# A change to a kernel

A Trainium2 kernel in Tile. Each change is traced through the code before it is run; then its result is given, and at the end why.

## The inputs

From the reference program:

~~~python
kernel_name = 'mk_gnn_preln_d1_gnn_r8_bad59f'
def setup_inputs(seed: int=0):
    np.random.seed(seed)
    _w = jnp.asarray
    def _rec_inputs():
        import jax
        import jax.numpy as jnp
        _gk = jax.random.key(seed)
        x = -0.0003713 + 1 * jax.random.normal(jax.random.fold_in(_gk, 1), (12500, 256), jnp.float32)
        src = jax.random.randint(jax.random.fold_in(_gk, 2), (200000,), 0, 12500, jnp.int32)
        dst = jnp.minimum((12500 * jax.random.uniform(jax.random.fold_in(_gk, 3), (200000,)) ** 2.0).astype(jnp.int32), 99999)
        _o = jnp.argsort(dst, stable=True)
        src = src[_o]
        dst = dst[_o]
        return (x, src, dst)
    x, src, dst = _rec_inputs()
    def _L0_gnn_setup():
        import jax, jax.numpy as jnp
        import numpy as np
        N, HID, HEADS = (6250, 256, 8)
        D = HID // HEADS
        E = 100000
        def _gnn_layer(x, edge_index, Wq, bq, Wk, bk, Wv, bv, Wskip, bskip, gamma, beta):
            n = x.shape[0]
            src, dst = (edge_index[0], edge_index[1])
            q = (x @ Wq + bq).reshape(n, HEADS, D)
            k = (x @ Wk + bk).reshape(n, HEADS, D)
            v = (x @ Wv + bv).reshape(n, HEADS, D)
            logits = jnp.einsum('ehd,ehd->eh', q[dst], k[src]) / jnp.sqrt(jnp.float32(D))
            seg_max = jax.ops.segment_max(logits, dst, num_segments=n)
            expv = jnp.exp(logits - seg_max[dst])
            denom = jax.ops.segment_sum(expv, dst, num_segments=n)
            attn = expv / denom[dst]
            agg = jax.ops.segment_sum(attn[:, :, None] * v[src], dst, num_segments=n)
            out = agg.reshape(n, HID) + (x @ Wskip + bskip)
            h = jax.nn.gelu(out, approximate=False)
            y = x + h
            mu = jnp.mean(y, axis=-1, keepdims=True)
            var = jnp.var(y, axis=-1, keepdims=True)
            return (y - mu) / jnp.sqrt(var + 1e-05) * gamma + beta
        key = jax.random.key(seed)
        ks = jax.random.split(key, 12)
        s = 0.02
        x = jax.random.normal(ks[0], (N, HID), dtype=jnp.float32)
        edge_index = jax.random.randint(ks[1], (2, E), 0, N, dtype=jnp.int64)
        Wq = jax.random.normal(ks[2], (HID, HID), dtype=jnp.float32) * s
        bq = jnp.zeros((HID,), dtype=jnp.float32)
        Wk = jax.random.normal(ks[3], (HID, HID), dtype=jnp.float32) * s
        bk = jnp.zeros((HID,), dtype=jnp.float32)
        Wv = jax.random.normal(ks[4], (HID, HID), dtype=jnp.float32) * s
        bv = jnp.zeros((HID,), dtype=jnp.float32)
        Wskip = jax.random.normal(ks[5], (HID, HID), dtype=jnp.float32) * s
        bskip = jnp.zeros((HID,), dtype=jnp.float32)
        gamma = jnp.ones((HID,), dtype=jnp.float32)
        beta = jnp.zeros((HID,), dtype=jnp.float32)
        return {'x': x, 'edge_index': edge_index, 'Wq': Wq, 'bq': bq, 'Wk': Wk, 'bk': bk, 'Wv': Wv, 'bv': bv, 'Wskip': Wskip, 'bskip': bskip, 'gamma': gamma, 'beta': beta}
    _L0_gnn_all = _L0_gnn_setup()
    _L0_gnn_in = {k: v for k, v in _L0_gnn_all.items() if k in ('Wq', 'bq', 'Wk', 'bk', 'Wv', 'bv', 'Wskip', 'bskip', 'gamma', 'beta')}
    del _L0_gnn_all
    return {'x': x, 'src': src, 'dst': dst, 'L0_gnn_Wq': _L0_gnn_in['Wq'], 'L0_gnn_bq': _L0_gnn_in['bq'], 'L0_gnn_Wk': _L0_gnn_in['Wk'], 'L0_gnn_bk': _L0_gnn_in['bk'], 'L0_gnn_Wv': _L0_gnn_in['Wv'], 'L0_gnn_bv': _L0_gnn_in['bv'], 'L0_gnn_Wskip': _L0_gnn_in['Wskip'], 'L0_gnn_bskip': _L0_gnn_in['bskip'], 'L0_gnn_gamma': _L0_gnn_in['gamma'], 'L0_gnn_beta': _L0_gnn_in['beta']}
~~~

## The kernel

This version passes the check below. Parts that the changes do not touch are left out, as marked.

~~~python
import math
from contextlib import ExitStack
import concourse.bass as bass
import concourse.tile as tile
from concourse import mybir
from concourse._compat import with_exitstack
from concourse.bass import ds
from concourse.masks import make_identity
F32 = mybir.dt.float32
BF16 = mybir.dt.bfloat16
I32 = mybir.dt.int32
AF = mybir.ActivationFunctionType
OP = mybir.AluOpType
AX = mybir.AxisListType
SP = mybir.EngineType.SP
PSUM = bass.MemoryType.PSUM
DRAM = bass.MemoryType.DRAM
P = 128
HEADS = 8
BIG = 1.0e38
OFF = 1 << 20
EPS = 1e-5
S = 8
K = 3
CH = K * P
WN = 64
PAD = 127.0
IN_RANGE = "every node's number in the tables made on the chip is clamped to the list of nodes"
@with_exitstack
def gnn_kernel(ctx: ExitStack, tc: tile.TileContext, x, src, dst, Wq, bq, Wk, bk, Wv, bv,
               Wskip, bskip, gamma, beta, out):
    nc = tc.nc
    N, HID = x.shape
    E = src.shape[0]
    D = HID // HEADS
    KC = HID // P
    SUMS = HEADS * (D + 1)
    KV = 2 * HID
    NBLK = N // P + 1
    NP = NBLK * P
    NB = next(n for n in (7, 6, 5, 4, 3, 2, 1) if NBLK % n == 0)
    assert HID % P == 0 and NP + P <= OFF and NBLK <= P and N > P
    dram = ctx.enter_context(tc.tile_pool(name="dram", bufs=1, space=DRAM))
    consts = ctx.enter_context(tc.tile_pool(name="consts", bufs=1))
    q_tab = dram.tile([NP + WN, HID], F32, name="q_tab")
    kv_tab = dram.tile([NP, KV], F32, name="kv_tab")
    st_tab = dram.tile([NP, 2], F32, name="st_tab")
    ident = consts.tile([P, P], F32, name="ident")
    make_identity(nc, ident)
# ... lines 50 to 55 left out
    def weights(t, w):
        nc.sync.dma_start(t, w.rearrange("(c p) n -> p c n", p=P))
    def rows(t, a):
        nc.scalar.dma_start(t, bass.AP(tensor=a.tensor, offset=a.offset, ap=[[0, P], [1, HID]]))
    def transposed(pool, psum, h):
        ps = psum.tile([P, KC, P], F32, name="ps_t")
        for c in range(KC):
            nc.tensor.transpose(ps[:, c, :], h[:, c * P:(c + 1) * P], ident)
        hT = pool.tile([P, KC, P], F32, name="hT")
        nc.scalar.copy(hT, ps)
        return hT
    def norm_stats(pool, t, mean, rstd):
        n = t.shape[1]
# ... lines 69 to 74 left out
        nc.scalar.activation(rstd, mv[:, :, 1], AF.Sqrt, bias=eps)
        nc.vector.reciprocal(rstd, rstd)
    def project():
        with tc.tile_pool(name="proj_c", bufs=1) as cpool, \
                tc.tile_pool(name="proj", bufs=2) as pool, \
                tc.tile_pool(name="proj_ps", bufs=2, space=PSUM) as psum:
            w_kv = cpool.tile([P, KC, 2 * HID], F32, name="w_kv")
            w_q = cpool.tile([P, KC, HID], F32, name="w_q")
            for t, w in ((w_kv[:, :, :HID], Wk), (w_kv[:, :, HID:], Wv), (w_q, Wq), (w_s, Wskip)):
                weights(t, w)
            b_kv = cpool.tile([P, 2 * HID], F32, name="b_kv")
            b_q = cpool.tile([P, HID], F32, name="b_q")
            for t, a in ((b_kv[:, :HID], bk), (b_kv[:, HID:], bv), (b_q, bq), (b_s, bskip),
                         (gam, gamma), (bet, beta)):
                rows(t, a)
            qscale = 1.0 / math.sqrt(D)
            nc.vector.tensor_scalar(b_q, b_q, qscale, None, op0=OP.mult)
            zero = cpool.tile([WN, HID], F32, name="zero")
            nc.vector.memset(zero, 0.0)
            nc.scalar.dma_start(q_tab[NP:, :], zero)
            for b0 in range(0, NBLK, NB):
                xt = pool.tile([P, NB, HID], F32, name="x_in")
                blocks = min(NB, N // P - b0)
                if blocks < NB:
                    nc.vector.memset(xt[:, blocks, :], 0.0)
                if blocks:
                    nc.sync.dma_start(xt[:, :blocks, :], x[b0 * P:(b0 + blocks) * P, :]
                                      .rearrange("(b p) d -> p b d", p=P))
                if blocks < NB and N % P:
                    nc.sync.dma_start(xt[:N % P, blocks, :], x[(b0 + blocks) * P:, :])
                mr = pool.tile([P, NB, 2], F32, name="mr")
                norm_stats(pool, xt, mr[:, :, 0], mr[:, :, 1])
                rq = pool.tile([P, NB], F32, name="rq")
                nc.vector.tensor_scalar(rq, mr[:, :, 1], qscale, None, op0=OP.mult)
                hc = pool.tile([P, NB, HID], F32, name="hc")
                for b in range(NB):
                    nc.vector.tensor_scalar(hc[:, b, :], xt[:, b, :], mr[:, b, 0:1], 0.0,
                                            op0=OP.subtract, op1=OP.max)
                qo = pool.tile([P, NB, HID], F32, name="qo")
                kvo = pool.tile([P, NB, KV], F32, name="kvo")
                for b in range(NB):
                    hT = transposed(pool, psum, hc[:, b, :])
                    ps_q = psum.tile([P, HID], F32, name="ps_q")
                    ps_kv = psum.tile([P, 2 * HID], F32, name="ps_kv")
                    for c in range(KC):
                        nc.tensor.matmul(ps_kv, hT[:, c, :], w_kv[:, c, :], start=c == 0,
                                         stop=c == KC - 1)
                    for c in range(KC):
                        nc.tensor.matmul(ps_q, hT[:, c, :], w_q[:, c, :], start=c == 0,
                                         stop=c == KC - 1)
                    rs = mr[:, b, 1:2]
                    nc.vector.scalar_tensor_tensor(kvo[:, b, :], ps_kv, rs, b_kv, op0=OP.mult,
                                                   op1=OP.add)
                    nc.vector.scalar_tensor_tensor(qo[:, b, :], ps_q, rq[:, b:b + 1], b_q,
                                                   op0=OP.mult, op1=OP.add)
# ... lines 130 to 141 stand in the diff
        nmr = pool.tile([P, n], F32, name="nmr")
        nc.vector.scalar_tensor_tensor(nmr, mr[:, :, 0], -1.0, mr[:, :, 1], op0=OP.mult,
                                       op1=OP.mult)
        for b in range(n):
            nc.scalar.activation(h[:, b, :], xt[:, b, :], AF.Relu, scale=mr[:, b, 1:2],
                                 bias=nmr[:, b:b + 1])
        for b in range(n):
            hT = transposed(pool, psum, h[:, b, :])
            ps = psum.tile([P, HID], F32, name="ps_s")
            for c in range(KC):
                nc.tensor.matmul(ps, hT[:, c, :], w_s[:, c, :], start=c == 0, stop=c == KC - 1)
            nc.vector.tensor_tensor(o[:, b, :], ps, o[:, b, :], op=OP.add)
        nc.scalar.activation(o, o, AF.Gelu)
        nc.vector.tensor_add(o, o, h)
        mean = pool.tile([P, n], F32, name="mean2")
        rstd = pool.tile([P, n], F32, name="rstd2")
        norm_stats(pool, o, mean, rstd)
        nm = pool.tile([P, n], F32, name="nm2")
        nc.vector.scalar_tensor_tensor(nm, mean, -1.0, rstd, op0=OP.mult, op1=OP.mult)
        for b in range(n):
            nc.scalar.activation(o[:, b, :], o[:, b, :], AF.Identity, scale=rstd[:, b:b + 1],
                                 bias=nm[:, b:b + 1])
        nc.vector.tensor_mul(o, o, gam[:, None, :].to_broadcast([P, n, HID]))
        nc.gpsimd.tensor_add(xt, xt, bet[:, None, :].to_broadcast([P, n, HID]))
        nc.vector.tensor_add(o, o, xt)
    LEN = -(-E // S)
    NST = -(-(LEN + LEN // 128) // (CH - 1))
    SLACK = NST * (CH - 1) - LEN
    NT = NP + P
    NSLOT = NBLK + S
    pl = ctx.enter_context(tc.tile_pool(name="plan", bufs=1))
    flag = pl.tile([1, 2], I32, name="flag")
# ... lines 174 to 180 stand in the diff
        make_plan(tc, pool, ep, psum, src, dst, N, LEN, NST, SLACK, NT, dram, ident, flag,
                  idx, d0_row, slot_row, e_tab, pen_tab)
    fits = nc.values_load(flag[0:1, 0:1], min_val=0, max_val=1)
    with tc.If(fits > 0) as branch:
        table = dram.tile([S, NT, SUMS], F32, name="table")
        walk_streams(tc, N, HID, NST, ident, idx, d0_row, e_tab, pen_tab, q_tab, kv_tab, table)
        tab = table.rearrange("s n d -> (s n) d")
        with tc.tile_pool(name="fin", bufs=2) as pool, \
                tc.tile_pool(name="fin_ps", bufs=2, space=PSUM) as psum:
            for i0 in range(0, NSLOT, 7):
                n = min(7, NSLOT - i0)
                xt = pool.tile([P, n, HID], F32, name="x_f")
                sums = pool.tile([P, n, SUMS], F32, name="sums")
                mr = pool.tile([P, n, 2], F32, name="mr_f")
                o = pool.tile([P, n, HID], F32, name="o")
                at = []
                for b in range(n):
                    node = nc.values_load(slot_row[0:1, 0, i0 + b:i0 + b + 1], engines=[SP],
                                          min_val=0, max_val=N - P,
                                          skip_runtime_bounds_check_because=IN_RANGE)
                    row = nc.values_load(slot_row[0:1, 1, i0 + b:i0 + b + 1], engines=[SP],
                                         min_val=0, max_val=S * NT - P,
                                         skip_runtime_bounds_check_because=IN_RANGE)
# ... lines 204 to 210 stand in the diff
                                          skip_runtime_bounds_check_because=IN_RANGE)
                    nc.sync.dma_start(out[ds(node, P), :], o[:, b, :])
    with branch.Else():
        gtab = dram.tile([NP + P, SUMS + HEADS], F32, name="gtab")
        walk_partitions(tc, src, dst, N, NP, HID, ident, flag, q_tab, kv_tab, gtab, dram)
        with tc.tile_pool(name="gfin", bufs=2) as pool, \
                tc.tile_pool(name="gfin_ps", bufs=2, space=PSUM) as psum:
            for b0 in range(0, NBLK, NB):
                xt = pool.tile([P, NB, HID], F32, name="x_f")
                sums = pool.tile([P, NB, SUMS], F32, name="sums")
                mr = pool.tile([P, NB, 2], F32, name="mr_f")
                o = pool.tile([P, NB, HID], F32, name="o")
                blocks = min(NB, N // P - b0)
                if blocks < NB:
                    nc.vector.memset(xt[:, blocks, :], 0.0)
                if blocks:
                    nc.sync.dma_start(xt[:, :blocks, :], x[b0 * P:(b0 + blocks) * P, :]
                                      .rearrange("(b p) d -> p b d", p=P))
                if blocks < NB and N % P:
                    nc.sync.dma_start(xt[:N % P, blocks, :], x[(b0 + blocks) * P:, :])
# ... lines 231 to 237 stand in the diff
                if blocks < NB and N % P:
                    nc.sync.dma_start(out[(b0 + blocks) * P:, :], o[:N % P, blocks, :])
def heads(a):
    return a.rearrange("p (h d) -> p h d", h=HEADS)
def mirrored(a, first, n):
    return bass.AP(tensor=a.tensor, offset=a.offset + first + n - 1, ap=[a.ap[0], [-1, n]])
def load_edges(nc, pool, a, E, C, fill, name):
    t = pool.tile([P, C], I32, name=name)
# ... lines 246 to 251 left out
def load_next(nc, pool, dst, E, C, N):
    nxt = pool.tile([P, 1], I32, name="nxt_i")
    nc.vector.memset(nxt, N)
    starts = E // C if E % C else E // C - 1
    nc.gpsimd.dma_start(nxt[:starts], bass.AP(tensor=dst.tensor, offset=dst.offset + C,
                                              ap=[[C, starts], [1, 1]]))
    return nxt
def make_plan(tc, pool, ep, psum, src, dst, N, LEN, NST, SLACK, NT, dram, ident, flag, idx, d0_row,
              slot_row, e_tab, pen_tab):
    nc = tc.nc
    E = src.shape[0]
    STEP = CH - 1
    C = -(-max(E, (S - 1) * LEN + SLACK + STEP * NST + 1) // P)
    dst_p = dram.tile([1 + P * C, 1], I32, name="dst_p")
    src_p = dram.tile([1 + P * C, 1], I32, name="src_p")
    d0_d = dram.tile([NST, S], I32, name="d0_d")
    worst = pool.tile([P, 2], F32, name="worst")
    nc.vector.memset(worst, 0.0)
    zero = ep.tile([1, 1], I32, name="zero_i")
# ... lines 271 to 278 left out
    nc.vector.tensor_tensor(d[:, :C], d[:, :C], d[:, 1:], op=OP.is_gt)
    nc.vector.tensor_reduce(worst[:, 0:1], d[:, :C], AX.X, OP.max)
# ... lines 281 to 283 left out
    hd = ep.tile([NST, S - 1, SLACK + 1], I32, name="hd")
    ld = ep.tile([NST, 1], I32, name="ld")
# ... lines 286 to 294 left out
    nc.vector.tensor_tensor(hf[:, :, 1:], hf[:, :, 1:],
                            hf[:, :, 0:1].to_broadcast([NST, S - 1, SLACK]), op=OP.is_equal)
    more = pool.tile([NST, S - 1], F32, name="more")
    nc.vector.tensor_reduce(more, hf[:, :, 1:], AX.X, OP.add)
# ... lines 299 to 301 left out
    nc.vector.memset(begin[:, S:], float(E))
# ... lines 303 to 307 left out
    nc.vector.tensor_scalar(at, begin[:, :S], step, None, op0=OP.add)
    at_i = pool.tile([NST, S], I32, name="at_i")
# ... lines 310 to 312 left out
    nc.vector.tensor_scalar(lim, lim, 1.0, None, op0=OP.add)
    dch = pool.tile([NST, S, CH + 1], I32, name="dch")
    sch = pool.tile([NST, S, CH], I32, name="sch", tag="sch")
# ... lines 316 to 322 left out
    for s in range(S):
        ps = psum.tile([P, K, NST], F32, name="ps_i")
        for j in range(K):
            nc.tensor.transpose(ps[:, j, :], sf[:, s, j * P:(j + 1) * P], ident[:NST, :NST])
        nc.vector.tensor_copy(idx[:, s], ps)
    df = pool.tile([NST, S, CH + 1], F32, name="df")
    nc.vector.tensor_copy(df[:, :, :CH], dch[:, :, :CH])
    nc.vector.tensor_copy(df[0:1, 1:, 0:1], df[0:1, 1:, 1:2])
    nc.vector.memset(df[0:1, 0:1, 0:1], 0.0)
    d0 = pool.tile([NST, S], F32, name="d0")
    nc.vector.tensor_tensor(d0, df[:, :, 0], last, op=OP.min)
    turn = pool.tile([NST, S], F32, name="turn")
    nc.vector.tensor_tensor(turn, df[:, :, CH - 1], last, op=OP.min)
    nc.vector.tensor_sub(turn, turn, d0)
    d0_i = pool.tile([NST, S], I32, name="d0_i")
    nc.vector.tensor_scalar(d0_i, d0, 0.0, float(N - 1), op0=OP.max, op1=OP.min)
# ... lines 339 to 343 left out
                   allow_small_or_imprecise_dtypes=True)
    real = sf
    nc.vector.memset(real, 1.0)
    nc.vector.tensor_tensor(real[:, :, 1:CH], slot[:, None, 1:].to_broadcast([NST, S, CH - 1]),
                            lim[:, :, None].to_broadcast([NST, S, CH - 1]), op=OP.is_lt)
    nc.vector.tensor_copy(df[:, :, 0], d0)
    dl = df[:, :, :CH]
    nc.vector.tensor_tensor(dl, dl, d0[:, :, None].to_broadcast([NST, S, CH]), op=OP.subtract)
# ... lines 352 to 358 stand in the diff
    pen = pool.tile([NST, S, CH + 1], F32, name="pen", tag="sch")
    nc.vector.memset(pen[:, :, 0:1], -BIG)
    nc.vector.memset(pen[:, :, CH:], -BIG)
    nc.vector.tensor_tensor(pen[:, :, 1:CH], dl[:, :, 1:], dl[:, :, :CH - 1], op=OP.is_equal)
    nc.vector.tensor_scalar(pen[:, :, 1:CH], pen[:, :, 1:CH], BIG, -BIG, op0=OP.mult,
# ... lines 364 to 376 stand in the diff
    sq = dch
# ... lines 378 to 385 stand in the diff
    nn = pool.tile([1, S + 1], F32, name="nn")
    nc.vector.memset(nn, float(N))
# ... lines 388 to 394 stand in the diff
    nc.vector.memset(bad[:, 2], 0.0)
    nc.vector.tensor_scalar(bad[:, 2, :S - 1], more[0:1, :], float(SLACK), None, op0=OP.is_ge)
    blk = pool.tile([1, S], I32, name="blk")
    nc.vector.tensor_scalar(blk, cnt[:, 0], float(P - 1), None, op0=OP.add)
    nc.vector.tensor_scalar(blk, blk, P.bit_length() - 1, None, op0=OP.arith_shift_right)
    nc.vector.tensor_copy(cnt[:, 1], blk)
    cum = pool.tile([1, S], F32, name="cum")
    one = pool.tile([1, S], F32, name="one")
    nc.vector.memset(one, 1.0)
    nc.vector.tensor_tensor_scan(cum, one, cnt[:, 1], 0.0, op0=OP.mult, op1=OP.add)
    M = slot_row.shape[2]
# ... lines 406 to 411 left out
    nc.vector.tensor_tensor(ge, num[:, :, None].to_broadcast(big3),
                            cum[:, None, :S - 1].to_broadcast(big3), op=OP.is_ge)
    pos = pool.tile([1, 4, M], F32, name="pos")
    nc.vector.tensor_reduce(pos[:, 0], ge, AX.X, OP.add)
    for i, w in ((1, cnt[:, 0, :S - 1]), (2, cnt[:, 1, :S - 1]), (3, cnt[:, 0, 1:])):
        nc.vector.tensor_tensor(tmp, ge, w[:, None, :].to_broadcast(big3), op=OP.mult)
        nc.vector.tensor_reduce(pos[:, i], tmp, AX.X, OP.add)
    nc.vector.tensor_sub(num, num, pos[:, 2])
    nc.vector.scalar_tensor_tensor(num, num, float(P), pos[:, 1], op0=OP.mult, op1=OP.add)
    nc.vector.tensor_scalar(pos[:, 3], pos[:, 3], cnt[:, 0, 0:1], -float(P), op0=OP.add,
                            op1=OP.add)
    nc.vector.tensor_tensor(num, num, pos[:, 3], op=OP.min)
    nc.vector.tensor_scalar(num, num, 0.0, float(N - P), op0=OP.max, op1=OP.min)
    nc.vector.tensor_copy(slot_row[:, 0], num)
    nc.vector.scalar_tensor_tensor(num, pos[:, 0], float(NT), num, op0=OP.mult, op1=OP.add)
    nc.vector.tensor_copy(slot_row[:, 1], num)
    ps = psum.tile([2, P], F32, name="ps_w")
    nc.tensor.transpose(ps, worst, ident)
    both = pool.tile([2, 1], F32, name="both")
    nc.vector.tensor_reduce(both, ps, AX.X, OP.max)
    ps1 = psum.tile([1, 2], F32, name="ps_w")
    nc.tensor.transpose(ps1, both, ident[:2, :2])
# ... lines 434 to 436 left out
    nc.vector.tensor_reduce(w2[:, 2:3], bad, AX.XY, OP.max)
    nc.vector.tensor_reduce(w2[:, 3:4], w2[:, 0:3], AX.X, OP.max)
    nc.vector.tensor_scalar(flag[:, 0:1], w2[:, 3:4], -1.0, 1.0, op0=OP.mult, op1=OP.add)
def walk_streams(tc, N, HID, NST, ident, idx, d0_row, e_tab, pen_tab, q_tab, kv_tab, table):
    nc = tc.nc
    KV = kv_tab.shape[1]
    SUMS = HID + HEADS
    D = HID // HEADS
    SH = S * HEADS
    with ExitStack() as es:
# ... lines 447 to 467 stand in the diff
            sq = np_.tile(shape, F32, name="near_s")
            nc.vector.tensor_mul(sq, n, n)
            nc.vector.tensor_copy(low_i, sq)
            nc.vector.tensor_scalar(low_i, low_i, 127, None, op0=OP.bitwise_and)
            nc.vector.tensor_copy(low, low_i)
# ... lines 473 to 480 stand in the diff
            nc.vector.tensor_scalar(acc, acc, pick[:, 1:2], None, op0=OP.add)
            for r, t in ((3, sq), (4, low)):
                nc.vector.scalar_tensor_tensor(acc, t, pick[:, r:r + 1], acc, op0=OP.mult,
# ... lines 484 to 489 stand in the diff
        work = pool_of("work", 2)
        qe_ps = pool_of("qe_ps", 2, space=PSUM)
        hot_ps = pool_of("hot_ps", 1, space=PSUM)
        xt_ps = pool_of("xt_ps", 1, space=PSUM)
        w_ps = pool_of("w_ps", 1, space=PSUM)
        ag_ps = pool_of("ag_ps", 1, space=PSUM)
        ones = one.tile([P, 1], F32, name="ones")
# ... lines 497 to 524 stand in the diff
                tensor=pen_tab.tensor, offset=pen_tab.offset + c * 2 * S * (CH + 1),
                ap=[[CH + 1, 2 * S], [0, HEADS], [1, CH + 1]]))
            qw = early.tile([P, S // 2, HID], F32, name="qw")
            for s in range(S):
                nc.sync.dma_start(qw[s % 2 * WN:(s % 2 + 1) * WN, s // 2, :],
                                  q_tab[ds(node(c, s), WN), :])
            return et, pen, qw
        def gather(c):
            kv = []
            for j in range(K):
                t = gath.tile([P, S, KV], F32, name="kv")
                for s in range(S):
                    nc.gpsimd.indirect_dma_start(
                        out=t[:, s, :], out_offset=None, in_=kv_tab[:, :],
                        in_offset=bass.IndirectOffsetOnAxis(ap=idx[:, s, j, c:c + 1], axis=0))
# ... lines 540 to 556 stand in the diff
            L = work.tile([P, K, SH], F32, name="L")
            for j in range(K):
                prod = work.tile([P, S, HID], F32, name="prod", bufs=1)
                for g in range(S // 4):
                    ps = qe_ps.tile([P, 2, 2, HID], F32, name="ps_qe")
                    for a in range(2):
                        for b in range(2):
                            r = slice(b * WN, (b + 1) * WN)
                            nc.tensor.matmul(ps[:, b, a, :], to_e[r, 2 * g + a, j * P:(j + 1) * P],
                                             qw[r, 2 * g + a, :], start=True, stop=True)
                    four = slice(4 * g, 4 * g + 4)
                    nc.vector.tensor_tensor(
                        prod[:, four, :].rearrange("p (a b) d -> p a b d", a=2),
                        ps.rearrange("p b a d -> p a b d"),
                        kv[j][:, four, :HID].rearrange("p (a b) d -> p a b d", a=2), op=OP.mult)
                nc.vector.tensor_reduce(L[:, j, :].rearrange("p (s h) -> p s h", s=S),
                                        prod.rearrange("p s (h d) -> p s h d", h=HEADS),
                                        AX.X, OP.add)
            return L
        def softmax(L, pen, top):
            xt = xt_ps.tile([P, CH], F32, name="ps_x")
            for j in range(K):
                nc.tensor.transpose(xt[:SH, j * P:(j + 1) * P], L[:, j, :], ident)
            nc.scalar.copy(xt[:SH, 0:1], top)
            X, R = xt[:SH, :], xt[SH:, :]
            M = work.tile([SH, CH], F32, name="M")
            W = work.tile([SH, CH], F32, name="W")
            nc.vector.tensor_tensor_scan(R, pen[:SH, :CH], X, -BIG, op0=OP.add, op1=OP.max)
            nc.vector.tensor_tensor_scan(mirrored(M, 0, CH), mirrored(pen[SH:, :], 1, CH),
                                         mirrored(R, 0, CH), -BIG, op0=OP.add, op1=OP.max)
            nc.vector.tensor_tensor(W, X, M, op=OP.subtract)
            nc.scalar.activation(W, W, AF.Exp)
            w = w_ps.tile([P, K, SH], F32, name="ps_w")
# ... lines 590 to 648 stand in the diff
            if c + 1 < NST:
                kvs[c + 1] = gather(c + 1)
                hots[c + 1] = one_hots(ready[c + 1][0])
            (_, pen, qw), kv, (to_e, to_n) = ready.pop(c), kvs.pop(c), hots.pop(c)
# ... lines 653 to 660 stand in the diff
    KV = kv_tab.shape[1]
    D = HID // HEADS
    SUMS = HID + HEADS
    ROW = SUMS + HEADS
    T = 8
    C = -(-E // (P * T)) * T
    NCHUNK = C // T
    NBLK = NP // P
    LASTROW = NP + P - 1
    SC = HEADS * (T + 1)
    sorted_d = dram.tile([P * C, 2], I32, name="sorted_d")
    walk = ExitStack()
    edge = walk.enter_context(tc.tile_pool(name="edge", bufs=1))
    dst_i = load_edges(nc, edge, dst, E, C, N, "dst_g")
    src_i = load_edges(nc, edge, src, E, C, 0, "src_g")
    with tc.tile_pool(name="zero", bufs=1) as pool:
        zero = pool.tile([P, 7, ROW], F32, name="zero_t")
        nc.vector.memset(zero, 0.0)
        for b0 in range(0, NBLK, 7):
            n = min(7, NBLK - b0)
            nc.scalar.dma_start(table[b0 * P:(b0 + n) * P, :].rearrange("(b p) d -> p b d", p=P),
                                zero[:, :n, :])
        first0 = pool.tile([P, ROW], F32, name="first0")
        nc.vector.memset(first0[:, :SUMS], 0.0)
        nc.vector.memset(first0[:, SUMS:], -BIG)
        nc.scalar.dma_start(table[NP:, :], first0)
    unsorted = nc.values_load(flag[0:1, 1:2], min_val=0, max_val=1)
    with tc.If(unsorted > 0):
        sort_edges(tc, src_i, dst_i, sorted_d, ident, NBLK)
    same = edge.tile([P, C], F32, name="same")
    slot = edge.tile([P, C], I32, name="slot")
    label = edge.tile([P, 2], F32, name="label")
    with tc.tile_pool(name="prep", bufs=1) as pool:
# ... lines 694 to 698 left out
        nc.vector.tensor_tensor(same[:, 1:], d[:, 1:], d[:, :C - 1], op=OP.is_equal)
        own = pool.tile([P, 1], F32, name="own")
        nc.gpsimd.iota(own, pattern=[[0, 1]], base=NP, channel_multiplier=1,
                       allow_small_or_imprecise_dtypes=True)
        nc.vector.tensor_sub(own, own, label[:, 0:1])
        first = pool.tile([P, C], F32, name="prep_f")
        nc.vector.tensor_scalar(first, d, label[:, 0:1], None, op0=OP.is_equal)
        nc.vector.scalar_tensor_tensor(d, first, own, d, op0=OP.mult, op1=OP.add)
        nc.vector.scalar_tensor_tensor(slot[:, :C - 1], same[:, 1:], float(OFF), d[:, :C - 1],
                                       op0=OP.mult, op1=OP.add)
    PEN = []
    for i in range(2):
        pen = edge.tile([P, SC + 1], F32, name=f"pen{i}")
        nc.vector.memset(pen, -BIG)
        PEN.append(pen)
    gath = walk.enter_context(tc.tile_pool(name="gath", bufs=3))
    acc = walk.enter_context(tc.tile_pool(name="acc", bufs=4))
    small = walk.enter_context(tc.tile_pool(name="small", bufs=3))
# ... lines 717 to 731 left out
    for c in range(NCHUNK):
# ... lines 733 to 735 left out
        X = small.tile([P, HEADS, T + 1], F32, name="X")
        if c:
            nc.scalar.copy(X[:, :, 0], prev_m[:, :, T])
        else:
            nc.vector.memset(X[:, :, 0], 0.0)
        nc.vector.tensor_mul(qt, qt, kvt[:, :, :HID])
        nc.vector.tensor_reduce(X[:, :, 1:].rearrange("p h t -> p t h"),
                                qt.rearrange("p t (h d) -> p t h d", h=HEADS), AX.X, OP.add)
        pen = PEN[c % 2]
        nc.scalar.activation(
            pen[:, :SC].rearrange("p (h t) -> p h t", h=HEADS)[:, :, 1:],
            same[:, None, c * T:(c + 1) * T].to_broadcast([P, HEADS, T]), AF.Copy,
            scale=BIG, bias=-BIG)
        R = small.tile([P, HEADS, T + 1], F32, name="R")
        M = small.tile([P, HEADS, T + 1], F32, name="M")
        nc.vector.tensor_tensor_scan(R.rearrange("p h t -> p (h t)"), pen[:, :SC],
                                     X.rearrange("p h t -> p (h t)"), -BIG,
                                     op0=OP.add, op1=OP.max)
        nc.vector.tensor_tensor_scan(mirrored(M, 0, SC), mirrored(pen, 1, SC), mirrored(R, 0, SC),
                                     -BIG, op0=OP.add, op1=OP.max)
        W = small.tile([P, HEADS, T + 1], F32, name="W")
        nc.vector.tensor_sub(W, X, M)
        nc.scalar.activation(W, W, AF.Exp)
        A = acc.tile([P, T + 1, ROW], F32, name="A")
        if c:
            nc.vector.tensor_mul(heads(A[:, 0, :SUMS]), heads(prev_a[:, T, :SUMS]),
                                 W[:, :, 0:1].to_broadcast([P, HEADS, D + 1]))
        else:
            nc.vector.memset(A[:, 0, :SUMS], 0.0)
        a4 = A[:, 1:, :SUMS].rearrange("p t (h d) -> p t h d", h=HEADS)
        w3 = W[:, :, 1:].rearrange("p h t -> p t h")
        nc.vector.tensor_mul(a4[:, :, :, :D],
                             kvt[:, :, HID:].rearrange("p t (h d) -> p t h d", h=HEADS),
                             w3[:, :, :, None].to_broadcast([P, T, HEADS, D]))
        nc.scalar.copy(a4[:, :, :, D], w3)
        nc.scalar.copy(A[:, 1:, SUMS:], M[:, :, 1:].rearrange("p h t -> p t h"))
        for j in range(T):
            t = c * T + j
            nc.vector.scalar_tensor_tensor(A[:, j + 1, :SUMS], A[:, j, :SUMS], same[:, t:t + 1],
                                           A[:, j + 1, :SUMS], op0=OP.mult, op1=OP.add)
            if t < C - 1:
                s = nc.gpsimd.indirect_dma_start(
                    out=table[:, :],
                    out_offset=bass.IndirectOffsetOnAxis(ap=slot[:, t:t + 1], axis=0),
                    in_=A[:, j + 1, :], in_offset=None, bounds_check=LASTROW, oob_is_err=False)
                tc.declare_no_dep(s.ins, group="rows", reason="a row of the table is written once")
                tc.add_to_no_dep_group("rows", s.ins)
                scatters.append(s)
        prev_m, prev_a = M, A
    with tc.tile_pool(name="mrg", bufs=1) as pool, \
            tc.tile_pool(name="mrg_ps", bufs=1, space=PSUM) as psum:
        firsts = pool.tile([P, ROW], F32, name="firsts")
        ld = nc.sync.dma_start(firsts, table[NP:, :])
        for s in scatters[-6 * T:]:
            tc.add_manual_dep(ld.ins, s.ins.name,
                              mybir.DependencyInfo(mybir.DependencyClass.Sync,
                                                   mybir.DependencyReason.DATA),
                              reason="all rows are in the table")
        part = (firsts, prev_a[:, T, :])
        labT = pool.tile([P, 2, P], F32, name="labT")
        ps = psum.tile([P, 2, P], F32, name="ps_lab")
        for j in range(2):
            nc.tensor.transpose(ps[:, j, :], label[:, j:j + 1].to_broadcast([P, P]), ident)
        nc.vector.tensor_copy(labT, ps)
        eq = pool.tile([P, 2, 2, P], F32, name="eq")
        for i in range(2):
            nc.vector.tensor_scalar(eq[:, i], labT, label[:, i:i + 1], None, op0=OP.is_equal)
        pen = pool.tile([P, 2, 2, P], F32, name="mpen")
        nc.vector.tensor_scalar(pen, eq, BIG, -BIG, op0=OP.mult, op1=OP.add)
        best = pool.tile([P, 2, 2, HEADS], F32, name="best")
        wide = pool.tile([P, HEADS, P], F32, name="wide")
        for j in range(2):
            mT = psum.tile([P, HEADS, P], F32, name="ps_m")
            for h in range(HEADS):
                nc.tensor.transpose(mT[:, h, :],
                                    part[j][:, SUMS + h:SUMS + h + 1].to_broadcast([P, P]), ident)
# ... lines 812 to 831 left out
        before = pool.tile([P, 2, P], F32, name="before")
# ... lines 833 to 837 left out
        nc.vector.scalar_tensor_tensor(where, prior, float(OFF), label, op0=OP.mult, op1=OP.add)
        where_i = pool.tile([P, 2], I32, name="where_i")
        nc.vector.tensor_copy(where_i, where)
        for i in range(2):
# ... lines 842 to 844 left out
            row = pool.tile([P, ROW], F32, name=f"row{i}")
# ... lines 846 to 852 left out
def sort_edges(tc, src_i, dst_i, sorted_d, ident, nblk):
    nc = tc.nc
    C = dst_i.shape[1]
    with tc.tile_pool(name="srt", bufs=1) as one, tc.tile_pool(name="srt2", bufs=2) as two, \
            tc.tile_pool(name="srt_ps", bufs=1, space=PSUM) as psum:
# ... lines 858 to 867 left out
        ones = one.tile([P, P], F32, name="ones")
# ... lines 869 to 894 left out
        ps_a = psum.tile([P, nblk], F32, name="ps_a")
        ps_b = psum.tile([P, nblk], F32, name="ps_b")
        nc.tensor.matmul(ps_a, above, base, start=True, stop=True)
        nc.tensor.matmul(ps_b, ones, base, start=True, stop=True)
# ... lines 899 to 937 left out
def kernel(**inputs):
# ... lines 939 to 945 left out
    for name in _INS:
        a = _np.ascontiguousarray(inputs[name])
        arrays[f"in_{name}_dram"] = a
        args.append(nc.dram_tensor(f"in_{name}_dram", a.shape, _mybir.dt.from_np(a.dtype),
                                   kind="ExternalInput").ap())
    args.append(nc.dram_tensor("out_0_dram", inputs['x'].shape, _mybir.dt.float32,
# ... lines 952 to 956 left out
~~~

## The check

Each version is built for the chip and then run in the instruction-level simulator with its race detector on. The run must end, and the outputs must be finite and agree with the reference within bounds. A version can fail by a data race, a semaphore race, a deadlock, NaN or inf, wrong values, a read of memory that it has not written, or a refusal by the build. The simulator fills memory that was never written with NaN and refuses most reads of bytes that still belong to an earlier tile. Tile gives a tile its slot at its first write; tiles of one tag take their slots in the order in which the code first writes them, while other ready work may be reordered; a deadlock over slots is found when the kernel is built. The race detector takes semaphore waits and drains, with what follows from them, as order. Queue order serves between TensorE's matmuls and transposes, except in the row-tile case below; on another engine it does not order a compute instruction's write after an earlier compute instruction's read, whatever the distance. It also counts as data races, when nothing orders them, two engines on one PSUM bank and 32-partition quadrant, reads included; two matmuls from different row tiles of one tiling mode into one bank and quadrant; and two Pool instructions in which different Q7 cores both read or both write the same 16 partitions, the cores being counted from each operand's start partition. A wait on an engine's compute instruction covers its earlier compute instructions. Most reads of SBUF or PSUM bytes last written under another tensor's name are refused, padding included.

## Change 1, to the kernel above

~~~diff
--- before.py
+++ after.py
@@ -130,12 +130,11 @@
                 for tab, t in ((q_tab, qo), (kv_tab, kvo), (st_tab, mr)):
                     nc.sync.dma_start(tab[b0 * P:(b0 + NB) * P, :]
                                       .rearrange("(b p) d -> p b d", p=P), t)
-    def finish(pool, psum, n, xt, sums, mr, o):
-        s4 = sums.rearrange("p b (h d) -> p b h d", h=HEADS)
+    def finish(pool, psum, n, xt, sums, weights, mr, o):
         den = pool.tile([P, n, HEADS], F32, name="den")
-        nc.vector.tensor_scalar(den, s4[:, :, :, D], 1e-30, None, op0=OP.max)
+        nc.vector.tensor_scalar(den, weights, 1e-30, None, op0=OP.max)
         nc.vector.reciprocal(den, den)
-        nc.vector.tensor_mul(o.rearrange("p b (h d) -> p b h d", h=HEADS), s4[:, :, :, :D],
+        nc.vector.tensor_mul(o.rearrange("p b (h d) -> p b h d", h=HEADS), sums,
                              den[:, :, :, None].to_broadcast([P, n, HEADS, D]))
         nc.gpsimd.tensor_add(o, o, b_s[:, None, :].to_broadcast([P, n, HID]))
         h = pool.tile([P, n, HID], F32, name="h")
@@ -174,7 +173,7 @@
     idx = pl.tile([P, S, K, NST], I32, name="idx")
     d0_row = pl.tile([1, NST * S], I32, name="d0_row")
     slot_row = pl.tile([1, 2, NSLOT], I32, name="slot_row")
-    e_tab = dram.tile([NST, 5 * S, CH + 1], BF16, name="e_tab")
+    e_tab = dram.tile([NST, 6 * S, CH], BF16, name="e_tab")
     pen_tab = dram.tile([NST, 2, S, CH + 1], F32, name="pen_tab")
     with tc.tile_pool(name="pln", bufs=1) as pool, tc.tile_pool(name="pln_e", bufs=1) as ep,             tc.tile_pool(name="pln_ps", bufs=1, space=PSUM) as psum:
         project()
@@ -204,7 +203,9 @@
                     nc.sync.dma_start(xt[:, b, :], x[ds(node, P), :])
                     nc.sync.dma_start(sums[:, b, :], tab[ds(row, P), :])
                     nc.sync.dma_start(mr[:, b, :], st_tab[ds(node, P), :])
-                finish(pool, psum, n, xt, sums, mr, o)
+                finish(pool, psum, n, xt,
+                       sums[:, :, :HID].rearrange("p b (h d) -> p b h d", h=HEADS),
+                       sums[:, :, HID:], mr, o)
                 for b in range(n):
                     node = nc.values_load(slot_row[0:1, 0, i0 + b:i0 + b + 1], engines=[SP],
                                           min_val=0, max_val=N - P,
@@ -231,7 +232,8 @@
                 for t, tab, w in ((sums, gtab, SUMS), (mr, st_tab, 2)):
                     nc.sync.dma_start(t, tab[b0 * P:(b0 + NB) * P, :w]
                                       .rearrange("(b p) d -> p b d", p=P))
-                finish(pool, psum, NB, xt, sums, mr, o)
+                s4 = sums.rearrange("p b (h d) -> p b h d", h=HEADS)
+                finish(pool, psum, NB, xt, s4[:, :, :, :D], s4[:, :, :, D], mr, o)
                 if blocks:
                     nc.sync.dma_start(out[b0 * P:(b0 + blocks) * P, :]
                                       .rearrange("(b p) d -> p b d", p=P), o[:, :blocks, :])
@@ -352,7 +354,7 @@
     nc.vector.tensor_mul(dl, dl, real[:, :, :CH])
     far = pool.tile([NST, 1], F32, name="far")
     nc.vector.tensor_reduce(far, dl, AX.XY, OP.max)
-    nc.vector.tensor_scalar(worst[:NST, 1:2], far, float(WN), None, op0=OP.is_ge)
+    nc.vector.tensor_scalar(worst[:NST, 1:2], far, float(WN - 1), None, op0=OP.is_ge)
     nc.vector.tensor_scalar(real, real, -PAD, PAD, op0=OP.mult, op1=OP.add)
     nc.vector.tensor_add(dl, dl, real[:, :, :CH])
     nc.vector.tensor_scalar(dl, dl, 0.0, PAD, op0=OP.max, op1=OP.min)
@@ -364,13 +366,13 @@
                             op1=OP.add)
     for i in range(2):
         nc.sync.dma_start(pen_tab[:, i], pen)
-    nc.vector.memset(df[:, :, 0:1], PAD)
-    nc.vector.tensor_copy(df[:, :, CH:], turn[:, :, None])
     def row(r, make):
-        t = pool.tile([NST, S, CH + 1], BF16, name="row5", bufs=2)
+        t = pool.tile([NST, S, CH], BF16, name="row5", bufs=2)
         make(t)
         nc.sync.dma_start(e_tab[:, r * S:(r + 1) * S, :], t)
-    row(2, lambda t: nc.vector.tensor_copy(t, df))
+    row(5, lambda t: nc.vector.tensor_tensor(t, dl, turn[:, :, None].to_broadcast([NST, S, CH]),
+                                             op=OP.is_equal))
+    row(2, lambda t: nc.vector.tensor_copy(t, dl))
     row(3, lambda t: nc.vector.memset(t, 1.0))
     row(4, lambda t: nc.vector.memset(t, 1.0))
     nc.vector.tensor_mul(real, df, df)
@@ -378,8 +380,8 @@
     nc.vector.tensor_copy(sq, real)
     nc.vector.tensor_scalar(sq, sq, 127, None, op0=OP.bitwise_and)
     nc.vector.tensor_copy(df, sq)
-    row(1, lambda t: nc.vector.tensor_copy(t, df))
-    row(0, lambda t: nc.vector.tensor_tensor(t, real, df, op=OP.subtract))
+    row(1, lambda t: nc.vector.tensor_copy(t, dl))
+    row(0, lambda t: nc.vector.tensor_tensor(t, real[:, :, :CH], dl, op=OP.subtract))
     line = pool.tile([1, 2, S], F32, name="line")
     nc.vector.tensor_copy(line[:, 0, :], d0_row[:, :S])
     nc.vector.tensor_copy(line[:, 1, :], d0_row[:, (NST - 1) * S:])
@@ -388,7 +390,7 @@
     nc.vector.tensor_copy(nn[:, :S], line[:, 0, :])
     bad = pool.tile([1, 3, S], F32, name="bad")
     nc.vector.tensor_sub(bad[:, 0], nn[:, 1:], line[:, 1, :])
-    nc.vector.tensor_scalar(bad[:, 0], bad[:, 0], float(WN), None, op0=OP.is_gt)
+    nc.vector.tensor_scalar(bad[:, 0], bad[:, 0], float(WN - 1), None, op0=OP.is_gt)
     cnt = pool.tile([1, 2, S], F32, name="cnt")
     nc.vector.tensor_sub(cnt[:, 0], nn[:, 1:], nn[:, :S])
     nc.vector.tensor_scalar(bad[:, 1], cnt[:, 0], float(P), None, op0=OP.is_lt)
@@ -447,21 +449,22 @@
         def pool_of(name, bufs, **kw):
             return es.enter_context(tc.tile_pool(name=name, bufs=bufs, **kw))
         one = pool_of("wk1", 1)
-        near = one.tile([5 * S, S, WN], BF16, name="near")
+        near = one.tile([6 * S, S, WN], BF16, name="near")
+        near_n = one.tile([6 * S, S, WN], BF16, name="near_n")
         with tc.tile_pool(name="near", bufs=1) as np_:
-            shape = [5 * S, S, WN]
-            n = np_.tile(shape, F32, name="near_n")
+            shape = [6 * S, S, WN]
+            n = np_.tile(shape, F32, name="near_m")
             nc.gpsimd.iota(n, pattern=[[0, S], [1, WN]], base=0, channel_multiplier=0,
                            allow_small_or_imprecise_dtypes=True)
             grp = np_.tile(shape, F32, name="near_g")
             nc.gpsimd.iota(grp, pattern=[[1, S], [0, WN]], base=0, channel_multiplier=0,
                            allow_small_or_imprecise_dtypes=True)
-            pi = np_.tile([5 * S, 2], I32, name="near_p")
+            pi = np_.tile([6 * S, 2], I32, name="near_p")
             nc.gpsimd.iota(pi, pattern=[[0, 2]], base=0, channel_multiplier=1)
             nc.vector.tensor_scalar(pi[:, 0:1], pi[:, 0:1], S - 1, None, op0=OP.bitwise_and)
             nc.vector.tensor_scalar(pi[:, 1:2], pi[:, 1:2], S.bit_length() - 1, None,
                                     op0=OP.arith_shift_right)
-            pf = np_.tile([5 * S, 2], F32, name="near_f")
+            pf = np_.tile([6 * S, 2], F32, name="near_f")
             nc.vector.tensor_copy(pf, pi)
             low = np_.tile(shape, F32, name="near_l")
             low_i = np_.tile(shape, I32, name="near_i")
@@ -473,8 +476,8 @@
             nc.vector.tensor_sub(sq, sq, low)
             nc.vector.tensor_scalar(n, n, -2.0, None, op0=OP.mult)
             acc = np_.tile(shape, F32, name="near_a")
-            pick = np_.tile([5 * S, 5], F32, name="near_k")
-            for r in range(5):
+            pick = np_.tile([6 * S, 6], F32, name="near_k")
+            for r in range(6):
                 nc.vector.tensor_scalar(pick[:, r:r + 1], pf[:, 1:2], float(r), None,
                                         op0=OP.is_equal)
             nc.vector.tensor_scalar(acc, n, pick[:, 2:3], pick[:, 0:1], op0=OP.mult, op1=OP.add)
@@ -484,6 +487,10 @@
                                                op1=OP.add)
             nc.vector.tensor_scalar(grp, grp, pf[:, 0:1], None, op0=OP.is_equal)
             nc.vector.tensor_mul(near, acc, grp)
+            nc.vector.tensor_copy(near_n, near)
+            nc.vector.tensor_sub(pick[:, 3:4], pick[:, 3:4], pick[:, 5:6])
+            nc.vector.tensor_scalar(near_n[:, :, WN - 1:], grp[:, :, WN - 1:], pick[:, 3:4], None,
+                                    op0=OP.mult)
         gath = pool_of("gath", 6)
         early = pool_of("early", 3)
         hot = pool_of("hot", 2)
@@ -497,28 +504,17 @@
         nc.vector.memset(ones, 1.0)
         low0 = one.tile([SH, 1], F32, name="low0")
         nc.vector.memset(low0, -BIG)
-        own = one.tile([P, S // 2, S], F32, name="own")
-        of_s = one.tile([SH, S], F32, name="of_s")
-        of_h = one.tile([SH, HEADS], F32, name="of_h")
-        to_0 = one.tile([S, S // 2, P], F32, name="to_0")
-        nc.vector.memset(own, 0.0)
-        nc.vector.memset(to_0, 0.0)
-        for s in range(S):
-            nc.vector.memset(own[s % 2 * WN:(s % 2 + 1) * WN, s // 2, s:s + 1], 1.0)
-        nc.vector.tensor_reduce(of_s, ident[:SH, :SH].rearrange("p (s h) -> p s h", s=S), AX.X,
-                                OP.add)
-        nc.vector.tensor_reduce(of_h, ident[:SH, :SH].rearrange("p (s h) -> p h s", s=S), AX.X,
-                                OP.add)
-        for b in range(2):
-            nc.vector.tensor_copy(
-                to_0[:, :, b * WN],
-                ident[:S, :S].rearrange("p (i b) -> p i b", b=2)[:, :, b])
+        wden = []
+        for i in range(2):
+            t = one.tile([P, S, HEADS], F32, name=f"wden{i}")
+            nc.vector.memset(t, 1.0)
+            wden.append(t)
         def node(c, s):
             k = c * S + s
             return nc.values_load(d0_row[0:1, k:k + 1], engines=[SP], min_val=0, max_val=N - 1,
                                   skip_runtime_bounds_check_because=IN_RANGE)
         def prefetch(c):
-            et = early.tile([5 * S, CH + 1], BF16, name="et")
+            et = early.tile([6 * S, CH], BF16, name="et")
             nc.sync.dma_start(et, e_tab[c])
             pen = early.tile([P, CH + 1], F32, name="pen")
             nc.sync.dma_start(pen, bass.AP(
@@ -540,17 +536,16 @@
                 kv.append(t)
             return kv
         def one_hots(et):
-            to_e = hot.tile([P, S // 2, CH + 1], F32, name="to_e")
+            to_e = hot.tile([P, S // 2, CH], F32, name="to_e")
             to_n = hot.tile([P, K, S * WN], F32, name="to_n")
-            flat = near.rearrange("p s n -> p (s n)")
+            flat, flat_n = (t.rearrange("p s n -> p (s n)") for t in (near, near_n))
             for i in range(S // 2):
                 ps = hot_ps.tile([P, S * WN], F32, name="ps_hot")
-                nc.tensor.matmul(ps[:, :CH + 1], flat[:, i * P:(i + 1) * P], et, start=True,
-                                 stop=True)
-                nc.scalar.activation(to_e[:, i, :], ps[:, :CH + 1], AF.Relu, scale=-1.0, bias=ones)
+                nc.tensor.matmul(ps[:, :CH], flat[:, i * P:(i + 1) * P], et, start=True, stop=True)
+                nc.scalar.activation(to_e[:, i, :], ps[:, :CH], AF.Relu, scale=-1.0, bias=ones)
             for j in range(K):
                 ps = hot_ps.tile([P, S * WN], F32, name="ps_hot")
-                nc.tensor.matmul(ps, et[:, j * P:(j + 1) * P], flat, start=True, stop=True)
+                nc.tensor.matmul(ps, et[:, j * P:(j + 1) * P], flat_n, start=True, stop=True)
                 nc.scalar.activation(to_n[:, j, :], ps, AF.Relu, scale=-1.0, bias=ones)
             return to_e, to_n
         def logits(kv, qw, to_e):
@@ -590,59 +585,44 @@
             for j in range(K):
                 nc.tensor.transpose(w[:, j, :], W[:, j * P:(j + 1) * P], ident[:SH, :SH])
             return w, W, M
-        def carried(W, rows):
-            wm = work.tile([SH, HEADS], F32, name="wm")
-            nc.scalar.activation(wm, of_h, AF.Copy, scale=W[:, 0:1])
-            ps = w_ps.tile([S, HEADS], F32, name="ps_w")
-            nc.tensor.matmul(ps, of_s, wm, start=True, stop=True)
-            t = work.tile([S, SUMS], F32, name="going")
-            nc.vector.tensor_tensor(heads(t), heads(rows),
-                                    ps[:, :, None].to_broadcast([S, HEADS, SUMS // HEADS]),
-                                    op=OP.mult)
-            return t
-        def add_up(c, kv, w, to_e, to_n, going):
+        def add_up(c, kv, nxt, w, to_n):
             vw = []
             for j in range(K):
-                t = work.tile([P, S, HEADS, D + 1], F32, name="vw", bufs=K)
+                t = work.tile([P, S, SUMS], F32, name="vw", bufs=K)
                 wj = w[:, j, :].rearrange("p (s h) -> p s h", s=S)
                 nc.vector.tensor_tensor(
-                    t[:, :, :, :D], wj[:, :, :, None].to_broadcast([P, S, HEADS, D]),
+                    t[:, :, :HID].rearrange("p s (h d) -> p s h d", h=HEADS),
+                    wj[:, :, :, None].to_broadcast([P, S, HEADS, D]),
                     kv[j][:, :, HID:].rearrange("p s (h d) -> p s h d", h=HEADS), op=OP.mult)
-                nc.scalar.copy(t[:, :, :, D], wj)
-                vw.append(t.rearrange("p s h d -> p s (h d)"))
-            turn = work.tile([P, S // 2, S], F32, name="turn")
-            nc.vector.tensor_tensor(turn, own, to_e[:, :, CH:].to_broadcast([P, S // 2, S]),
-                                    op=OP.mult)
-            done = []
+                if j == 0:
+                    nc.vector.tensor_tensor(t[:, :, HID:], wj, wden[c % 2], op=OP.mult)
+                else:
+                    nc.scalar.copy(t[:, :, HID:], wj)
+                vw.append(t)
+            sums = work.tile([P, S // 2, SUMS], F32, name="sums_w")
             for i in range(S // 2):
                 ps = ag_ps.tile([P, SUMS], F32, name="ps_a")
-                if going is not None:
-                    nc.tensor.matmul(ps, to_0[:, i, :], going, start=True, stop=False,
-                                     skip_group_check=True)
                 for j in range(K):
                     for b in range(2):
                         s = 2 * i + b
                         nc.tensor.matmul(ps[b * WN:(b + 1) * WN, :],
                                          to_n[:, j, s * WN:(s + 1) * WN], vw[j][:, s, :],
-                                         start=j == 0 and going is None, stop=j == K - 1,
-                                         skip_group_check=True)
-                sums = work.tile([P, SUMS], F32, name="sums_w", bufs=5)
-                nc.scalar.copy(sums, ps)
-                done.append(sums)
+                                         start=j == 0, stop=j == K - 1, skip_group_check=True)
+                nc.scalar.copy(sums[:, i, :], ps)
                 for b in range(2):
-                    nc.sync.dma_start(table[2 * i + b, ds(node(c, 2 * i + b), WN), :],
-                                      sums[b * WN:(b + 1) * WN, :])
-            ps = ag_ps.tile([P, SUMS], F32, name="ps_a")
-            for i in range(S // 2):
-                nc.tensor.matmul(ps[:S, :], turn[:, i, :], done[i], start=i == 0,
-                                 stop=i == S // 2 - 1)
-            rows = work.tile([S, SUMS], F32, name="rows")
-            nc.scalar.copy(rows, ps[:S, :])
-            return rows
-        top, rows = low0, None
+                    nc.sync.dma_start(table[2 * i + b, ds(node(c, 2 * i + b), WN - 1), :],
+                                      sums[b * WN:(b + 1) * WN - 1, i, :])
+            if nxt is not None:
+                for b in range(2):
+                    r = (b + 1) * WN - 1
+                    nc.scalar.dma_start(nxt[0:1, b::2, HID:], sums[r:r + 1, :, :HID])
+                    nc.scalar.dma_start(wden[(c + 1) % 2][0:1, b::2, :], sums[r:r + 1, :, HID:])
+        top = low0
         ready = {c: prefetch(c) for c in range(2)}
         kvs = {0: gather(0)}
         hots = {0: one_hots(ready[0][0])}
+        nc.vector.memset(kvs[0][0][0:1, :, HID:], 0.0)
+        nc.vector.memset(wden[0][0:1], 0.0)
         for c in range(NST):
             if c + 2 < NST:
                 ready[c + 2] = prefetch(c + 2)
@@ -653,8 +633,7 @@
             L = logits(kv, qw, to_e)
             w, W, M = softmax(L, pen, top)
             top = M[:, CH - 1:]
-            going = None if rows is None else carried(W, rows)
-            rows = add_up(c, kv, w, to_e, to_n, going)
+            add_up(c, kv, kvs[c + 1][0] if c + 1 < NST else None, w, to_n)
 def walk_partitions(tc, src, dst, N, NP, HID, ident, flag, q_tab, kv_tab, table, dram):
     nc = tc.nc
     E = src.shape[0]
~~~

### Trace

1. The hunks, in order:
   - `finish` takes a weight view and a sum view instead of an interleaved `s4`.
   - `e_tab` becomes `[NST, 6 * S, CH]` in BF16.
   - Both callers of `finish` pass new views.
   - The span tests use `WN - 1`.
   - In `make_plan`, the memset of `df[:, :, 0:1]` and the copy into `df[:, :, CH:]` are removed. `row` is narrowed to CH, row 5 is added, and rows 0 to 2 read `dl`.
   - `near` grows to 48 partitions and `near_n` is added.
   - `own`, `of_s`, `of_h` and `to_0` go, and two `wden` tiles come.
   - `et` and `to_e` narrow to CH.
   - `carried` goes. `add_up` uses a split layout, one `sums_w` tile per chunk, and DMAs that carry one row into the next `kv` and `wden`.
   - The main loop is adjusted to match.

2. Layout of the sums. The stream table now holds 256 sums, then 8 weights. The caller passes `sums[:, :, :HID]` as `p b h d` and `sums[:, :, HID:]` as `[P, n, 8]`. The fallback keeps its interleaved rows of 33 and passes `s4[:, :, :, :D]` and `s4[:, :, :, D]`. `den` is `[P, n, HEADS]` in both cases, so the shapes agree. The parameter `weights` hides the helper of that name only inside `finish`, which does not call it. This closes.

3. `df` in `make_plan`. Which writes reach its CH+1 = 385 columns?
   - `df = pool.tile([NST, S, CH + 1], F32, name="df")` is followed by `tensor_copy(df[:, :, :CH], dch[:, :, :CH])`, which covers columns 0 to 383.
   - The two fixes to `df[0:1, ...]` touch column 0 from columns 0 and 1.
   - `tensor_copy(df[:, :, 0], d0)` writes column 0.
   - `dl = df[:, :, :CH]` carries the subtract, multiply, add and clamp, all on columns 0 to 383.
   - Column 384 was written by `nc.vector.tensor_copy(df[:, :, CH:], turn[:, :, None])`, which the diff removes.

4. Does anything still read column 384 before a write? The kept line `nc.vector.tensor_mul(real, df, df)` names the whole of `df`. It reads 385 columns for each of 8 streams on NST partitions. The first write to column 384 is now `nc.vector.tensor_copy(df, sq)`, which is later and is itself derived from that product. Lines 339 to 343 are left out. The printed tail `allow_small_or_imprecise_dtypes=True)` ends an iota, and `slot` is used right after it. Nothing printed shows a write of `df` there, and before the change none was needed, because the removed copy supplied the column.

5. Could `df` share a tag whose earlier tile left valid numbers there? Its tag is its own name, "df", in a pool of one buffer. The `tag="sch"` sharing belongs to `sch` and `pen`. Even if the address once held a projection tile, those bytes would belong to another tile, and the check refuses that read too. If the address is fresh, the bytes are the NaN fill. Either way the multiply reads bytes that `df` never wrote.

6. Does the bad column reach an output? `real[:, :, 384]` goes through `tensor_copy(sq, real)`, the AND with 127 and back to `df`. Row 1 then copies `dl`, and row 0 takes `real[:, :, :CH]` minus `dl`, so column 384 stops there. The results would not be polluted, but the read itself is enough for a failure.

7. Rows of `e_tab`. Row 5 compares `dl` with `turn` before `dl` is overwritten by the low bits, and row 2 copies `dl` at the same stage. Column 0 now holds 0, since `dl` there is d0 - d0, so position 0 can feed the carried value to node 0. Padding is 127 and an accepted span is below 63, so padding cannot equal `turn` in a plan that is accepted. This closes.

8. `near_n`. Its last column becomes `grp * (pick3 - pick5)`. Against rows of ones and the row 5 indicator, the matmul gives 1 - indicator. Relu(1 - that) is the indicator, so output row 63 collects the turning node's sum. `near` and `grp` are written before the copy and the scaling, and `pick` has 6 columns filled by `range(6)`. K is 48 on both operands. This closes.

9. `add_up`. `t[:, :, :HID]` and `t[:, :, HID:]` are both written before the matmul reads all 264 columns. A PSUM output of 264 fp32 is 1056 bytes, within one 2 KiB bank. The two halves lie in partitions 0-63 and 64-127, which are different quadrants. The Trainium skill's PSUM page states that `first_mm` clears per bank and written quadrant, so `start=j == 0` on each half does not disturb the other. The operand `wj` in PSUM with `wden` in SBUF is one PSUM tensor input. This closes.

10. The carry DMAs.
   - For b = 0, r is 63 and the streams are 0, 2, 4, 6. For b = 1, r is 127 and the streams are 1, 3, 5, 7.
   - Source and destination are `[1, 4, 256]`, then `[1, 4, 8]`.
   - `kvs[c + 1]` is gathered before `add_up(c)`, so the carry write follows the gather of the same bytes and Tile places the wait. `logits` reads only `:HID` of `kv`, and the carry writes only `HID:`.
   - For chunk 0, memsets zero the row and `wden[0][0:1]`. The last chunk passes None.
   - `wden` alternates: chunk c reads c % 2 while its carry writes the other. This closes.

11. Slots. `gath` has 6 buffers and two chunks of 3 are live, as before. `sums_w` has two buffers of 4 × 1056 = 4224 bytes, where there were five of 1056. `near_n` adds 1024 bytes and `wden` 512, while `to_0`, `own`, `turn`, `rows` and `going` go. Growth is negligible, and no wait cycle appears, because each carry depends only on the current chunk's sums, the finished gather and earlier readers.

12. Coverage of the table. Writes are 63 rows from d0, and the plan rejects spans of 63 or more within a chunk and end gaps above 63. A turning node's partial row is rewritten by the next chunk, which starts at that node. This closes.

13. Weighing. The one fault found is certain on every schedule: `tensor_mul(real, df, df)` takes in column 384 of `df`, whose only earlier writer was removed. It runs in the plan, before any walk. The forecast is a read of memory never written. NaN on the way is the nearest other label, and a pass remains possible only if an unseen line fills that column or the dead column is tolerated.

Verdict before the run: it reads memory that it has not written, or goes out of bounds (chance of passing: 10 in 100).

### Result

The version read memory that it had not written, or went out of bounds.

~~~text
RuntimeError: Attempt to read data for sbuf tensor df_2060 (id: 250) accessed memory that's partially uninitialized
~~~

## Trying a fix

Steps 3 and 4 found it: `df_2060` (id 250) is the tile `df`, "partially uninitialized" in column 384, which `tensor_mul(real, df, df)` reads. The repair limits the product to the 384 columns of `dl`, since no row of `e_tab` needs the extra column.

~~~diff
--- before.py
+++ after.py
@@ -376,5 +376,5 @@
     row(3, lambda t: nc.vector.memset(t, 1.0))
     row(4, lambda t: nc.vector.memset(t, 1.0))
-    nc.vector.tensor_mul(real, df, df)
+    nc.vector.tensor_mul(real[:, :, :CH], dl, dl)
     sq = dch
     nc.vector.tensor_copy(sq, real)
~~~

Columns 0 to 383 of `df` are all written, so the product reads nothing unwritten. `real` keeps a finite column 384 from its memset and the PAD scaling, so the whole-tile copy to `sq` and the later write of `df` stay valid. No tile or space is added. The remaining risk lies in the walk, which the first failure kept from running: the strided carry DMAs, the `wden` rotation and the 63-row stores. These traced cleanly, so a pass is likely. Chance of passing: 84 in 100.

The patched version passed the check.

The pass confirms that the product was the only refused read on the path that ran. A run takes one branch of `tc.If(fits > 0)`, and no message names it, so the pass speaks for the stream walk's new parts only if the plan's flag chose that branch; the patched version was not run on a chip. The patch cures the fault, since the multiply no longer takes in the unwritten column. It adds no order, gives up no part of the change and leaves no other printed place to mend. The later whole-tile copies read only values already written.

## Why change 1 failed

The deciding rule, that most reads of bytes never written are refused even when the result there is discarded, comes from the check. Before the change, `nc.vector.tensor_copy(df[:, :, CH:], turn[:, :, None])` protected the multiply by filling the column.

By the printed code only the checker objects: on a chip the stray column would pass through `real`, `sq` and back to `df` and stop there (not run).

The trace in hindsight. The forecast was right, and by the right cause. Step 4 decided it, and step 6 correctly found that the column never reaches an output.

One detail is false. Step 3 says the two fixes "touch column 0 from columns 0 and 1"; the copy reads column 1 only, `df[0:1, 1:, 1:2]`, and the other is a memset to 0.0.

Steps 3 to 5 relied on the left-out lines holding no write to that column, and the message together with the patched version's pass settles that doubt. If the run took the stream walk, that pass also supports the closures in steps 7 to 12 under this check, since it differs from the failing version by the one multiply. The trace named no second fault, and none showed.

To carry over. When a change narrows the consumers of a padded tile and drops the write of its pad column, check every remaining whole-tile operand, such as `tensor_mul(real, df, df)`, for a read of that column, even where the result there is discarded.
